# A change to a kernel

A Trainium2 kernel in raw Bass. Each change is traced through the code before it is run; then its result is given, and at the end why.

## The inputs

From the reference program:

~~~python
kernel_name = 'mk_hybrid_d1_jaxref_r8_ed8d17'
~~~

The reference program's inputs, by name, type and shape:

~~~text
L0_attn_a_hidden_states: float32 [2, 2048, 128]
L0_attn_a_Wq: float32 [1024, 128]
L0_attn_a_bq: float32 [1024]
L0_attn_a_Wk: float32 [1024, 128]
L0_attn_a_bk: float32 [1024]
L0_attn_a_Wv: float32 [1024, 128]
L0_attn_a_bv: float32 [1024]
L0_attn_a_Wo: float32 [128, 1024]
L0_attn_a_bo: float32 [128]
L0_attn_b_W: float32 [128, 384]
L0_ffn_w_router: float32 [128, 8]
L0_ffn_w1: float32 [8, 128, 512]
L0_ffn_b1: float32 [8, 512]
L0_ffn_w2: float32 [8, 512, 128]
L0_ffn_b2: float32 [8, 128]
~~~

## The kernel

This version passes the check below. Parts that the changes do not touch are left out, as marked.

~~~python
from contextlib import ExitStack
import concourse.bass as bass
from concourse import mybir
F32 = mybir.dt.float32
U32 = mybir.dt.uint32
I32 = mybir.dt.int32
F32R = mybir.dt.float32r
ALU = mybir.AluOpType
ACT = mybir.ActivationFunctionType
AX_X = mybir.AxisListType.X
P = 128
BATCH, SEQ, HID = 2, 2048, 128
TILES = BATCH * SEQ // P
SB_TILES = 4
SB = SB_TILES * P
NSB = TILES // SB_TILES
SB_PER_BATCH = NSB // BATCH
EPS = 1e-5
# ... lines 19 to 25 stand in the diff
GROUP = 2 * P
GROUPS = TILES * P * TOPK // GROUP + EXPERTS
BLOCKS = TILES * P // GROUP
XBLOCKS = (EXPERTS - 1) * BLOCKS + GROUPS
# ... lines 30 to 32 left out
BTILES = SEQ // P
START = 1
# ... lines 35 to 37 left out
    def sb(self, name, shape, dt=F32):
        return self.ctx.enter_context(self.nc.sbuf_tensor(name, shape, dt))
# ... lines 40 to 43 left out
class Chain:
    def __init__(self, eng, sem):
        self.eng, self.sem, self.base, self.n = eng, sem, 0, 0
    def enter(self, start, i, per):
        self.base, self.n = start + i * per, 0
# ... lines 49 to 53 left out
    def link(self, ins):
        self.mark(ins)
        self.wait()
def stand_alone(eng, s):
    eng.sem_inc(s.s_passed, 1)
NORM = "chain var std xn tp"
ROUTE = NORM + " xs lg sh ex both cnt slot total"
EXPERT = "t xT xl w1 w2 h gelu y yT z yo"
# ... lines 62 to 68 stand in the diff
    "last": "chain sum",
}
def window_constants(nc, pool, s):
    nc.gpsimd.memset(s.masks[:, :, :], 0.0).then_inc(s.s_mask, 1)
# ... lines 73 to 83 left out
    nc.gpsimd.memset(s.V[:, :, :, :, :], 1.0)
# ... lines 85 to 92 left out
def combine(nc, ch, s, got, gathered, i):
    ch.eng.wait_ge(gathered[i * SB_TILES // PART], 16 * TOPK * PART)
    for r in range(TOPK):
        for t in range(i * SB_TILES, (i + 1) * SB_TILES):
            ins = nc.vector.scalar_tensor_tensor(s.x[:, t, :], got[:, t, r, :], s.pick[:, t, r:r + 1],
                                                 s.x[:, t, :], ALU.mult, ALU.add)
        ch.link(ins)
def norm_stage(nc, sems, tag, s, first=False, router=False, collect=False):
    split = router and not s.split
    with ExitStack() as ctx:
# ... lines 103 to 107 left out
        tp = m.psum(f"tp{tag}", [P, 2, SB])
        S = s.signals[f"norm{tag}"]
        if router:
            xs = m.sb(f"xs{tag}", [P, 2, SB])
# ... lines 112 to 123 left out
            lg = m.psum(f"lg{tag}", [P, 2, SB])
            cnt = m.psum(f"cnt{tag}", [P, 2, SB])
# ... lines 126 to 137 left out
        if split:
            @block.sync
            def _(sp):
                for to, of in s.late:
                    sp.dma_start(to, of).then_inc(s.s_late, 16)
        @block.vector
        def _(dve):
            ch = Chain(dve, S["chain"])
            wide = [P, SB_TILES, EXPERTS]
            copy = nc.vector.tensor_copy
            def statistics(i):
# ... lines 149 to 155 left out
                ch.link(ins)
                me, mo, ve, vo = (stats[:, r, k] for k in (1, 4, 2, 5))
                ch.mark(nc.vector.tensor_tensor(tmp[:, 0, r], me, mo, ALU.add))
                ch.mark(nc.vector.tensor_tensor(tmp[:, 1, r], me, mo, ALU.subtract))
                ch.link(nc.vector.tensor_tensor(tmp[:, 2, r], ve, vo, ALU.add))
                ch.mark(nc.vector.tensor_scalar(mean[:, r], tmp[:, 0, r], 0.5, None, ALU.mult))
                ch.link(nc.vector.scalar_tensor_tensor(tmp[:, 3, r], tmp[:, 1, r], 0.25, tmp[:, 1, r],
                                                       ALU.mult, ALU.mult))
                ch.link(nc.vector.scalar_tensor_tensor(tmp[:, 4, r], tmp[:, 2, r], 1.0 / HID, tmp[:, 3, r],
                                                       ALU.mult, ALU.add))
                nc.vector.tensor_scalar(tmp[:, 5, r], tmp[:, 4, r], EPS, None, ALU.add).then_inc(S["var"], 1)
            def normalise(i):
                r = tiles(i)
                dve.wait_ge(S["std"], START + i + 1)
                ch.link(nc.vector.reciprocal(rstd[:, r], tmp[:, 0, r]))
                if not router and i >= 2:
                    dve.wait_ge(S["tp"], START + i - 1)
                for k in range(SB_TILES):
                    t = i * SB_TILES + k
                    ins = nc.vector.tensor_scalar(normalised(i)[:, k, :], s.x[:, t, :], mean[:, t:t + 1],
                                                  rstd[:, t:t + 1], ALU.subtract, ALU.mult)
                ins.then_inc(S["xn"], 1)
            def shift(i):
# ... lines 179 to 181 left out
                ch.link(nc.vector.tensor_reduce(red[:, 0, r], logits, AX_X, ALU.max))
                nc.vector.tensor_tensor(sh[:, r, :], logits, red[:, 0, r].unsqueeze(2).to_broadcast(wide),
                                        ALU.subtract).then_inc(S["sh"], 1)
            def choose(i):
                r = tiles(i)
                dve.wait_ge(S["ex"], START + i + 1)
                ch.link(nc.vector.tensor_reduce(red[:, 1, r], ex[:, r, :], AX_X, ALU.add))
                ch.link(nc.vector.reciprocal(red[:, 2, r], red[:, 1, r]))
                ch.link(nc.vector.tensor_tensor(pr[:, r, :], ex[:, r, :],
                                                red[:, 2, r].unsqueeze(2).to_broadcast(wide), ALU.mult))
                for t in range(r.start, r.stop):
                    ins = nc.vector.max(top[:, t, :], pr[:, t, :])
                ch.link(ins)
# ... lines 195 to 197 left out
                ch.link(copy(s.pick[:, r, :], top[:, r, 0:TOPK]))
                ch.link(copy(tf[:, r, :], ti[:, r, :]))
                for k in range(TOPK):
                    ch.mark(nc.vector.tensor_tensor(hot[:, k, r, :], s.iota[:, :].unsqueeze(1).to_broadcast(wide),
                                                    tf[:, r, k:k + 1].to_broadcast(wide), ALU.is_equal))
                ch.wait()
                ch.link(nc.vector.tensor_tensor(both[:, r, :], hot[:, 0, r, :], hot[:, 1, r, :], ALU.add))
                for t in range(r.start, r.stop):
                    ch.link(nc.vector.tensor_tensor(acc[:, t + 1, :], acc[:, t, :], both[:, t, :], ALU.add))
                dve.sem_inc(S["both"], 1)
            def assign(i):
# ... lines 209 to 211 left out
                ch.link(nc.vector.tensor_tensor(place[:, r, :], before,
                                                s.base[:, :].unsqueeze(1).to_broadcast(wide), ALU.add))
# ... lines 214 to 217 left out
                copy(s.slot[:, :, r], slotf[:, :, r]).then_inc(S["slot"], 1)
            def groups():
                dve.wait_ge(S["total"], START + 1)
                ch.link(nc.vector.tensor_scalar(fewi[:, 0, :], cnt[:, 0, 0:EXPERTS], float(GROUP - 1), None, ALU.add))
                ch.link(nc.vector.tensor_scalar(fewi[:, 1, :], fewi[:, 0, :], GROUP.bit_length() - 1, None,
                                                ALU.logical_shift_right))
                ch.link(copy(few[:, 0, :], fewi[:, 1, :]))
                a, step = 0, 1
                while step < EXPERTS:
                    ch.mark(copy(few[:, a + 1, 0:step], few[:, a, 0:step]))
                    ch.link(nc.vector.tensor_tensor(few[:, a + 1, step:], few[:, a, step:],
                                                    few[:, a, 0:EXPERTS - step], ALU.add))
                    a, step = a + 1, 2 * step
                shape = [P, GROUPS, EXPERTS]
                ch.mark(nc.vector.tensor_scalar(few[:, 4, :], few[:, 0, :], -1.0, float(BLOCKS), ALU.mult, ALU.add))
                ch.link(nc.vector.tensor_tensor(past[:, :, :], s.groupno[:, :].unsqueeze(2).to_broadcast(shape),
                                                few[:, a, :].unsqueeze(1).to_broadcast(shape), ALU.is_ge))
                ch.mark(nc.vector.tensor_reduce(emf[:, 0, :], past[:, :, 0:EXPERTS - 1], AX_X, ALU.add))
                ch.link(nc.vector.tensor_tensor(skip[:, :, :], past[:, :, :],
                                                few[:, 4, :].unsqueeze(1).to_broadcast(shape), ALU.mult))
                ch.link(nc.vector.tensor_reduce(emf[:, 1, :], skip[:, :, 0:EXPERTS - 1], AX_X, ALU.add))
                ch.link(nc.vector.tensor_tensor(emf[:, 2, :], emf[:, 1, :], s.groupno[:, :], ALU.add))
                ch.mark(copy(s.emap[:, :], emf[:, 0, :]))
                ch.mark(copy(s.gmap[:, :], emf[:, 2, :]))
                ch.link(nc.vector.tensor_tensor(few[:, 5, :], few[:, a, :], few[:, 0, :], ALU.subtract))
                ch.link(nc.vector.scalar_tensor_tensor(few[:, 6, :], few[:, 5, :], float(GROUP), s.base[:, :],
                                                       ALU.mult, ALU.subtract))
                ch.link(nc.vector.tensor_tensor(
                    picked[:, :, :, :].rearrange("p k t e -> p (k t) e"), hot[:, :, :, :].rearrange("p k t e -> p (k t) e"),
                    few[:, 6, :].unsqueeze(1).to_broadcast([P, TOPK * TILES, EXPERTS]), ALU.mult))
                ch.link(nc.vector.tensor_reduce(yslotf[:, :, :], picked[:, :, :, :], AX_X, ALU.add))
                ch.link(nc.vector.tensor_tensor(yslotf[:, :, :], yslotf[:, :, :], slotf[:, :, :], ALU.add))
                ch.mark(copy(s.yslot[:, :, :], yslotf[:, :, :]))
            if router:
                ch.link(nc.vector.memset(acc[:, 0, :], 0.0))
            for i in range(NSB + 2):
                if router and 0 <= i - 2 < NSB:
                    shift(i - 2)
                if i < NSB:
                    statistics(i)
                if 0 <= i - 1 < NSB:
                    normalise(i - 1)
                if router and 0 <= i - 2 < NSB:
# ... lines 261 to 270 left out
        def _(act):
            if first:
                act.wait_ge(s.s_wqkvo, 64)
                for w, high in ((s.wq, s.wqh), (s.wk, s.wkh)):
                    nc.scalar.copy(high[:, :, :], w[:, :, :]).then_inc(S["high"], 1)
            for i in range(NSB + 2):
                if router and 0 <= i - 2 < NSB:
# ... lines 278 to 280 left out
                if i < NSB:
                    act.wait_ge(S["var"], START + i + 1)
                    nc.scalar.activation(tmp[:, 0, tiles(i)], tmp[:, 5, tiles(i)], ACT.Sqrt).then_inc(S["std"], 1)
                if 0 <= i - 1 < NSB:
                    act.wait_ge(S["tp"], START + i)
                    if router:
                        if i >= 3:
                            act.wait_ge(S["lg"], START + i - 2)
                        nc.scalar.copy(xs[:, (i - 1) % 2, :], tp[:, (i - 1) % 2, :]).then_inc(S["xs"], 1)
                    else:
                        nc.scalar.copy(s.xT[:, (i - 1) * SB:i * SB], tp[:, (i - 1) % 2, :]).then_inc(S["xT"], 1)
            if split:
                act.wait_ge(s.s_late, 48)
                for e in range(EXPERTS):
                    nc.scalar.copy(s.w1h[:, e, :], s.w1[:, e, :]).then_inc(S["high"], 1)
        @block.tensor
        def _(pe):
# ... lines 298 to 300 left out
            def count(i):
# ... lines 302 to 307 left out
                nc.tensor.matmul(to, s.ones[:, :], acc[:, tiles(i), :].rearrange("p t e -> p (t e)"),
                                 start=False, stop=True).then_inc(S["cnt"], 1)
            for i in range(NSB + 1):
                if i < NSB:
# ... lines 312 to 314 left out
                    for t in range(SB_TILES):
                        ins = nc.tensor.transpose(tp[:, i % 2, t * P:(t + 1) * P], normalised(i)[:, t, :],
                                                  s.ident[:, :])
                    ins.then_inc(S["tp"], 1)
                    if router:
# ... lines 320 to 322 left out
                        for t in range(SB_TILES):
                            ins = nc.tensor.matmul(lg[:, i % 2, t * EXPERTS:(t + 1) * EXPERTS],
                                                   xs[:, i % 2, t * P:(t + 1) * P], s.w_router[:, :],
# ... lines 326 to 329 left out
            if router:
                pe.wait_ge(S["slot"], START + NSB - 1)
                nc.tensor.matmul(cnt[:, 0, 0:EXPERTS], s.ones[:, :], acc[:, TILES, :], start=True,
# ... lines 333 to 356 left out
def window_stage(nc, sems, s):
    with ExitStack() as ctx:
        m = Memory(nc, ctx)
        xs = m.sb("xs", [P, SB])
        xh, xl = (m.sb(n, [P, 2, SB], F32R) for n in ("xh", "xl"))
        Q = [m.sb(n, [P, QBUF, SB], F32R) for n in ("Qh", "Ql")]
        sums = m.sb("sums", [P, 2, SB])
        K, V, masks, mask = s.K, s.V, s.masks, s.mask
        lin, rot = s.lin, s.rot
# ... lines 366 to 373 stand in the diff
        ps = m.psum("ps", [P, 2, SB])
        pt = m.psum("pt", [P, 2, 2, 2, P])
        po = m.psum("po", [P, 2, SB])
        pout = m.psum("pout", [P, SB_TILES, P])
        S = s.signals["window"]
# ... lines 379 to 383 left out
        def pos(sb):
            return bass.ts(sb % SB_PER_BATCH, SB)
        @block.tensor
        def _(pe):
            def project(high, low, c, sb):
                for n, (w, x) in enumerate(((high, xh), (high, xl), (low, xh))):
                    ins = nc.tensor.matmul(pj[:, :], w[:, c, :], x[:, bass.ds(sb % 2, 1), :].rearrange("p o t -> p (o t)"),
                                           start=(n == 0), stop=(n == 2))
                return ins
# ... lines 393 to 399 stand in the diff
                project(s.wkh, s.wkl, c, sb).then_inc(S["k_ps"], 1)
            def project_v(v, c):
                pe.wait_ge(S["k_sb"], START + v + 1)
                for t in range(SB_TILES):
                    ins = nc.tensor.matmul(pj[:, t * P:(t + 1) * P], xs[:, t * P:(t + 1) * P], s.wv[:, c, :],
                                           start=True, stop=True)
                ins.then_inc(S["v_ps"], 1)
            def scores(c, b, u, G, first=False):
# ... lines 408 to 410 left out
                for h in range(2):
                    if not first:
                        pe.wait_ge(S["max"], START + 2 * G - 1 + h)
                    r = slice(h * HD, (h + 1) * HD)
# ... lines 415 to 418 left out
            def transposes(b, G, first=False):
                pe.wait_ge(S["p"], START + 2 * G + 2)
                if not first:
                    pe.wait_ge(S["pt"], START + G - 1)
                for h in range(2):
                    for kb in range(2):
                        ins = nc.tensor.transpose(pt[:, b % 2, h, kb, :], sc[:, b % 2, h, kb * P:(kb + 1) * P],
                                                  s.ident[:, :])
                ins.then_inc(S["t"], 1)
            def values(c, b, u, G):
                pe.wait_ge(S["pt"], START + G + 1)
                if b == 0:
# ... lines 431 to 448 stand in the diff
            def project_out(u, c, sb):
# ... lines 450 to 464 stand in the diff
                project_q(v, v, 0, head=True)
                project_k(v, v, 0)
                project_v(v, v)
# ... lines 468 to 470 left out
            with pe.Fori(0, NSB) as sb:
                for c in range(CHUNKS):
                    u, v, vc, vsb = units(sb, c)
                    for b in range(SB_TILES):
                        G = SB_TILES * u + b
                        if b < 2:
                            scores(c, b + 2, u, G + 2)
                        else:
# ... lines 479 to 485 stand in the diff
                        if b == 3:
                            project_v(v, vc)
                        values(c, b, u, G)
                        if b == 1:
                            if vc == 0:
# ... lines 491 to 505 stand in the diff
                    act.wait_ge(S["pv"], START + G - 1)
                nc.scalar.copy(pT[:, b % 2, :, :, :], pt[:, b % 2, :, :, :]).then_inc(S["pt"], 1)
            def read_q(v, c, v0=False):
# ... lines 509 to 511 left out
                nc.scalar.activation(lin[:, 0, :], pj[:, :], ACT.Identity, bias=s.bq[:, c:c + 1]).then_inc(S["q_sb"], 1)
            def read_k(v, c, v0=False):
# ... lines 514 to 516 left out
                nc.scalar.activation(lin[:, 1, :], pj[:, :], ACT.Identity, bias=s.bk[:, c:c + 1]).then_inc(S["k_sb"], 1)
            def high(v, c, which):
                act.wait_ge(S["k_sum" if which else "q_sum"], START + v + 1)
                if which:
                    act.wait_ge(S["k_prev"], START + v + 1)
                to = K[0][:, c, P:] if which else Q[0][:, c % QBUF, :]
                nc.scalar.copy(to, sums[:, which, :]).then_inc(S["k_high" if which else "q_high"], 1)
# ... lines 524 to 533 stand in the diff
                read_q(v, v, v0=(v == 0))
                read_k(v, v, v0=(v == 0))
# ... lines 536 to 555 stand in the diff
                            high(v, vc, 0)
                        if b == 3 and c == 2:
                            act.wait_ge(S["k_ps"], START + CHUNKS * sb)
# ... lines 559 to 565 stand in the diff
            def maxima(c, b, G, first=False):
                dve.wait_ge(S["s"], START + G + 1)
                if not first:
                    dve.wait_ge(S["t"], START + G - 1)
                stand_alone(dve, s)
                for h in range(2):
                    nc.vector.tensor_tensor_reduce(sc[:, b % 2, h, :], ps[:, h, 0:2 * P],
                                                   (mask0 if b == 0 else mask)[:, :], -float(HD) ** -0.5, 3e38,
                                                   ALU.add, ALU.min, mx[:, b % 2, h:h + 1]).then_inc(S["max"], 1)
            def turn(v, sb, which, src, w0):
# ... lines 576 to 578 left out
                stand_alone(dve, s)
                nc.vector.stream_shuffle(rot[:, which, :], lin[:, which, :], swap).then_inc(
                    S["q_sh" if which == 0 else "k_sh"], 1)
                nc.vector.tensor_tensor(lin[:, which, :], lin[:, which, :], s.cos[:, pos(sb)], ALU.mult).then_inc(
                    S["q_cos" if which == 0 else "k_cos"], 1)
            def low(v, c, which):
                dve.wait_ge(S["k_high" if which else "q_high"], START + v + 1)
                to, high = (x[:, c, P:] if which else x[:, c % QBUF, :] for x in ((K if which else Q)[1], (K if which else Q)[0]))
                nc.vector.tensor_tensor(to, sums[:, which, :], high.bitcast(F32), ALU.subtract).then_inc(
                    S["k_rdy" if which else "q_rdy"], 1)
# ... lines 589 to 612 stand in the diff
                turn(v, 0, 0, "q_sb", v == 0)
                turn(v, 0, 1, "k_sb", v == 0)
                keep_v(v, v)
                if v == 0:
                    low(0, 0, 0)
                    low(0, 0, 1)
            maxima(0, 0, 0, first=True)
            maxima(0, 1, 1, first=True)
            start = ch.base + ch.n
            with dve.Fori(0, NSB) as sb:
                ch.enter(start, sb, 2 * CHUNKS + 1)
                for c in range(CHUNKS):
                    u, v, vc, vsb = units(sb, c)
                    for b in range(SB_TILES):
                        G = SB_TILES * u + b
                        if b == 2 and c == CHUNKS - 1:
                            ch.link(nc.vector.tensor_copy(mask0[:, :], masks[:, (sb + 1) % SB_PER_BATCH, :]))
                        maxima(c, (b + 2) % SB_TILES, G + 2)
                        if b == 1:
                            low(u + 1, (c + 1) % CHUNKS, 1)
                        if b == 0:
                            low(u + 1, (c + 1) % CHUNKS, 0)
                        if b == 2:
                            turn(v, vsb, 0, "q_sb", False)
# ... lines 637 to 646 stand in the diff
            sp.wait_ge(s.s_zero, 1)
            part = s.xg.rearrange("(n j) (r p) d -> n p (j r) d", n=ZERO_DMAS, p=P)
            for n in range(ZERO_DMAS):
                sp.dma_start(part[n], s.zeros[:, :].unsqueeze(1).to_broadcast(
                    [P, XBLOCKS // ZERO_DMAS * GROUP // P, HID])).then_inc(s.s_zeroed, 16)
            sp.wait_ge(s.s_zeroed, 16 * ZERO_DMAS)
        @block.gpsimd
        def _(pool):
            ch = Chain(pool, S["pool"])
            pool.sem_inc(S["k_rdy"], CHUNKS)
            def low_x(sb):
                pool.wait_ge(S["xh"], START + sb + 1)
                stand_alone(pool, s)
# ... lines 660 to 666 stand in the diff
                stand_alone(pool, s)
                nc.gpsimd.tensor_tensor(rot[:, which, :], rot[:, which, :], s.sin[:, pos(sb)], ALU.mult).then_inc(S["pool"], 1)
                ch.n += 1
                ch.wait()
                pool.wait_ge(S["q_cos" if which == 0 else "k_cos"], START + v + 1)
                pool.wait_ge(S["k_rdy" if which else "q_rdy"], START + v + (CHUNKS if which else 0))
# ... lines 673 to 680 stand in the diff
                nc.gpsimd.tensor_copy(K[1][:, c, 0:P], K[1][:, c, SB:]).then_inc(S["k_prev"], 1)
# ... lines 682 to 687 stand in the diff
            for v in range(2):
                unit(v, v, 0)
            start = ch.base + ch.n
            with pool.Fori(0, NSB) as sb:
                ch.enter(start, sb, 2 * CHUNKS)
                for c in range(CHUNKS):
                    u, v, vc, vsb = units(sb, c)
                    if vc == 0:
                        pool.wait_ge(S["v_ps"], START + CHUNKS * (sb + 1))
                        stand_alone(pool, s)
# ... lines 698 to 704 stand in the diff
        xt = m.sb(f"xt{tag}", [P, 4, GROUP // P, P])
        xh, xl = (m.sb(f"{n}{tag}", [P, 2, GROUP], F32R) for n in ("xh", "xl"))
        w1s = m.sb(f"w1s{tag}", [P, 2, 2, FFN], F32R)
# ... lines 708 to 711 left out
        px = m.psum(f"px{tag}", [P, SB])
        ph = m.psum(f"ph{tag}", [P, 2, HCHUNKS, GROUP])
        py = m.psum(f"py{tag}", [P, 2, SB])
        pz = m.psum(f"pz{tag}", [P, SB])
        S = s.signals[f"experts{tag}"]
# ... lines 717 to 751 left out
        def _(sp):
            def fetch(g, k):
                sp.dma_start(xt[:, k, :, :], rows(s.xg, g)).then_inc(load[k], 16)
            def body(jj, k, gs):
                j = STEP * jj + k
                if not outside(jj, k, STEP):
                    sp.wait_ge(S["t"], START + j + 1)
                    fetch(gs[STEP], k)
                if not outside(jj, k, -1):
                    sp.wait_ge(S["yo"], START + j)
                    store(j - 1, k + 1)
            def store(j, k):
                sp.dma_start(rows(s.yg, j), yo[:, k % 2, :, :]).then_inc(stored[k % 2], 16)
            for k in range(STEP):
                fetch(place(sp, k), k)
            turns(sp, body)
            sp.wait_ge(S["yo"], START + GROUPS)
            store(GROUPS - 1, GROUPS - 1)
            for k in range(2):
                sp.wait_ge(stored[k], 16 * (GROUPS // 2))
        @block.tensor
        def _(pe):
            def turn(j, k, nth):
                pe.wait_ge(load[k % STEP], 16 * nth)
                for r in range(GROUP // P):
                    ins = nc.tensor.transpose(px[:, r * P:(r + 1) * P], xt[:, k % STEP, r, :], s.ident[:, :])
# ... lines 778 to 786 left out
            def turn_back(j, k):
                pe.wait_ge(S["yT"], START + j + 1)
                for r in range(GROUP // P):
                    ins = nc.tensor.transpose(pz[:, r * P:(r + 1) * P], yT[:, k % 2, r * P:(r + 1) * P], s.ident[:, :])
# ... lines 791 to 820 left out
        def _(act):
            def read(j, k):
                act.wait_ge(S["t"], START + j + 1)
                nc.scalar.copy(xh[:, k % 2, :], px[:, 0:GROUP]).then_inc(S["xT"], 1)
            def gelu(j, k, e):
                act.wait_ge(S["h"], START + j + 1)
                for i in range(HCHUNKS):
                    nc.scalar.activation(hT[:, k % 2, i, :], ph[:, k % 2, i, :], ACT.Gelu_apprx_tanh,
                                         bias=s.b1[:, bass.ds(e * HCHUNKS + i, 1)]).then_inc(S["gelu"], 1)
            def body(jj, k, es):
# ... lines 831 to 841 left out
                nc.scalar.activation(yT[:, k % 2, :], py[:, k % 2, 0:GROUP], ACT.Identity,
                                     bias=s.b2[:, bass.ds(es[0], 1)]).then_inc(S["yT"], 1)
# ... lines 844 to 886 left out
def full_stage(nc, sems, s):
    AHEAD = 7
    UBUF = AHEAD + 3
    with ExitStack() as ctx:
# ... lines 891 to 894 left out
        V = m.sb("bV", [P, BTILES, HID + 1])
# ... lines 896 to 899 left out
        pT = m.sb("bpT", [P, 2, 4, P])
# ... lines 901 to 904 left out
        pt = m.psum("bpt", [P, 2, 4, P])
        po = m.psum("bpo", [P, 2, SB])
        S = s.signals["full"]
# ... lines 908 to 914 left out
        def _(pe):
            pe.wait_ge(s.s_late, 48)
            with pe.Fori(0, BATCH) as b:
# ... lines 918 to 937 left out
                def scores(g):
                    i, c, k0, n = chunk[g]
                    if g >= 2:
                        pe.wait_ge(S["copy"], START + NCH * b + g - 1)
                    nc.tensor.matmul(ps[:, g % 2, 0:n * P], qT[:, i * P:(i + 1) * P], kT[:, k0 * P:(k0 + n) * P],
                                     start=True, stop=True).then_inc(S["s"], 1)
                def turn(g):
                    i, c, k0, n = chunk[g]
                    pe.wait_ge(S["p"], START + NCH * b + g + 1)
                    pe.wait_ge(S["pt"], START + NCH * b + max(g - 1, 0))
# ... lines 948 to 950 left out
                def values(g):
                    i, c, k0, n = chunk[g]
                    pe.wait_ge(S["pt"], START + NCH * b + g + 1)
# ... lines 954 to 958 left out
                    ins.then_inc(S["pv"], 1)
# ... lines 960 to 962 left out
                for g in range(NCH):
# ... lines 964 to 969 left out
                    if c == 0 and i > 0:
                        pe.wait_ge(S["pre_sb"], START + (BTILES - 1) * b + max(i - 2, 0))
                        nc.tensor.matmul(pp[:, i % 2, 0:HID + 1], s.ones[:, :], V[:, i - 1, :], start=True,
# ... lines 973 to 975 left out
        def _(act):
            with act.Fori(0, BATCH) as b:
                for a in range(8):
                    act.wait_ge(S["proj"], START + 12 * b + a + 1)
                    if a == 0:
                        act.wait_ge(S["pv"], START + NCH * b)
                    sl = slice(a % 4 * SB, (a % 4 + 1) * SB)
                    if a < 4:
                        ins = nc.scalar.copy(kT[:, sl], pp[:, a % 2, :])
# ... lines 985 to 987 left out
                def copy(g):
                    i, c, k0, n = chunk[g]
                    act.wait_ge(S["s"], START + NCH * b + g + 1)
                    if g >= UBUF:
                        act.wait_ge(S["t"], START + NCH * b + g - UBUF + 1)
                    nc.scalar.copy(U[:, g % UBUF, 0:n * P], ps[:, g % 2, 0:n * P]).then_inc(S["copy"], 1)
                def exponentials(g):
                    i, c, k0, n = chunk[g]
                    bias = st[:, i % UBUF, 1:2]
                    if c == 0:
                        act.wait_ge(S["bias"], START + BTILES * b + i + 1)
                        nc.scalar.activation(st[:, i % UBUF, 2:3], s.ones[:, 0:1], ACT.Exp, scale=-MASKED,
                                             bias=bias).then_inc(S["w0"], 1)
                    sl = U[:, g % UBUF, 0:n * P]
                    nc.scalar.activation(sl, sl, ACT.Exp, scale=-MASKED, bias=bias).then_inc(S["p"], 1)
                def read(g):
                    n = chunk[g][3]
                    act.wait_ge(S["t"], START + NCH * b + g + 1)
                    if g >= 2:
                        act.wait_ge(S["pv"], START + NCH * b + g - 1)
                    nc.scalar.copy(pT[:, g % 2, 0:n, :], pt[:, g % 2, 0:n, :]).then_inc(S["pt"], 1)
                for g in range(AHEAD - 1):
                    copy(g)
                exponentials(0)
                for g in range(NCH):
                    if g + AHEAD - 1 < NCH:
                        copy(g + AHEAD - 1)
# ... lines 1015 to 1018 left out
        def _(dve):
            ch = Chain(dve, S["chain"])
            nc.vector.memset(V[:, :, HID:], 1.0)
            dve.wait_ge(S["tri"], START + 2)
            with dve.Fori(0, BATCH) as b:
                ch.enter(0, b, MARKS)
                dve.wait_ge(S["proj"], START + 12 * b)
                nc.vector.tensor_copy(xs[:, :], s.xT[:, bass.ts(b, SEQ)]).then_inc(S["xs"], 1)
                for a in range(8, 12):
                    dve.wait_ge(S["proj"], START + 12 * b + a + 1)
                    if a == 8:
                        dve.wait_ge(S["pv"], START + NCH * b)
                        dve.wait_ge(S["pre"], START + (BTILES - 1) * b)
                    g = a % 4 * SB_TILES
                    nc.vector.tensor_copy(V[:, g:g + SB_TILES, 0:HID],
                                          pp[:, a % 2, :].rearrange("p (t d) -> p t d", t=SB_TILES)).then_inc(S["v"], 1)
                def take(g):
# ... lines 1036 to 1038 left out
                    dve.wait_ge(S["copy"], START + NCH * b + g + 1)
                    to = U[:, g % UBUF, 0:n * P]
                    if c == 0:
                        ch.link(nc.vector.tensor_tensor(to[:, 0:P], to[:, 0:P], tri[:, :], ALU.mult))
# ... lines 1043 to 1045 left out
                    if c == len(chunks[i]) - 1:
                        ch.wait()
                        ch.link(nc.vector.tensor_reduce(st[:, i % UBUF, 0:1], mn[:, i % UBUF, 0:c + 1], AX_X, ALU.min))
                        nc.vector.tensor_scalar(st[:, i % UBUF, 1:2], st[:, i % UBUF, 0:1], MASKED, None,
                                                ALU.mult).then_inc(S["bias"], 1)
                def finish(i):
                    if i > 0:
# ... lines 1053 to 1055 left out
                        else:
                            nc.vector.tensor_tensor(pre[:, :], pre[:, :], pp[:, i % 2, 0:HID + 1],
                                                    ALU.add).then_inc(S["pre_sb"], 1)
                        dve.wait_ge(S["pre_sb"], START + (BTILES - 1) * b + i)
                    dve.wait_ge(S["pv"], START + NCH * b + first[i + 1])
                    if i > 0:
                        dve.wait_ge(S["w0"], START + BTILES * b + i + 1)
                        ins = nc.vector.scalar_tensor_tensor(oo[:, :], pre[:, :], st[:, i % UBUF, 2:3],
                                                             po[:, i % 2, 0:HID + 1], ALU.mult, ALU.add)
                    else:
                        ins = nc.vector.tensor_copy(oo[:, :], po[:, 0, 0:HID + 1])
                    ins.then_inc(S["o"], 1)
                    dve.wait_ge(S["o"], START + BTILES * b + i + 1)
                    ch.link(nc.vector.reciprocal(st[:, i % UBUF, 3:4], oo[:, HID:]))
                    own = s.x[:, b * BTILES + i, :]
                    ch.mark(nc.vector.scalar_tensor_tensor(own, oo[:, 0:HID], st[:, i % UBUF, 3:4], own,
                                                           ALU.mult, ALU.add))
# ... lines 1073 to 1091 left out
def bass_hybrid(nc, hidden, wq, wk, wv, wo, bq, bk, bv, bo4, wb, w_router, w1, b1, w2, b2, cos, sin, out):
    with ExitStack() as ctx:
# ... lines 1094 to 1106 left out
        s.before = m.sb("before", [P, P])
# ... lines 1108 to 1110 left out
        s.b1 = m.sb("b1", [P, EXPERTS * HCHUNKS])
        s.b2 = m.sb("b2", [P, EXPERTS])
        s.w_router = m.sb("w_router", [P, EXPERTS])
        s.wb = m.sb("wb", [P, 3 * HID])
# ... lines 1115 to 1128 stand in the diff
            a = Memory(nc, actx)
            s.wv, s.wo = (a.sb(n, [P, CHUNKS, P]) for n in ("wv", "wo"))
            s.wqh, s.wql, s.wkh, s.wkl = (a.sb(n, [P, CHUNKS, P], F32R) for n in ("wqh", "wql", "wkh", "wkl"))
# ... lines 1132 to 1138 stand in the diff
            number = a.sb("number", [P, GROUPS], I32)
            s.cos, s.sin = (a.sb(n, [P, SEQ]) for n in ("cos", "sin"))
            tokens = hidden.rearrange("b (t p) d -> p (b t) d", p=P)
            with nc.Block() as block:
                @block.sync
                def _(sp):
                    for i in range(NSB):
                        r = slice(i * SB_TILES, (i + 1) * SB_TILES)
# ... lines 1147 to 1152 stand in the diff
                    for of_stage in s.signals.values():
                        for signal in of_stage.values():
                            pe.sem_inc(signal, START)
                @block.scalar
                def _(act):
                    for to, of in ((s.wq, wq), (s.wk, wk), (s.wv, wv), (s.wo, wo)):
                        act.dma_start(to[:, :, :], of).then_inc(s.s_wqkvo, 16)
                    for to, of in small:
                        act.dma_start(to[:, :], of).then_inc(s.s_small, 16)
                @block.gpsimd
                def _(pool):
                    nc.gpsimd.memset(s.ident[:, :], 0.0).then_inc(s.s_const, 1)
                    pool.wait_ge(s.s_const, 1)
                    nc.gpsimd.affine_select(out=s.ident[:, :], in_=s.ident[:, :], compare_op=ALU.not_equal,
# ... lines 1167 to 1175 left out
                def _(dve):
                    nc.vector.memset(s.zeros[:, :], 0.0).then_inc(s.s_zero, 1)
                    nc.vector.memset(s.ones[:, :], 1.0)
# ... lines 1179 to 1197 left out
def last_stage(nc, sems, s, out, s_out):
    with ExitStack() as ctx:
# ... lines 1200 to 1202 left out
        S = s.signals["last"]
# ... lines 1204 to 1209 left out
        def _(dve):
            ch = Chain(dve, S["chain"])
            for i in range(NSB):
                combine(nc, ch, s, got, gathered, i)
                dve.sem_inc(S["sum"], 1)
        @block.sync
        def _(sp):
            for i in range(NSB):
                sp.wait_ge(S["sum"], START + i + 1)
                r = slice(i * SB_TILES, (i + 1) * SB_TILES)
                sp.dma_start(tokens[:, r, :], s.x[:, r, :]).then_inc(s_out, 16)
            sp.wait_ge(s_out, 16 * NSB)
def kernel(**inputs):
    import numpy as _np
# ... lines 1224 to 1226 left out
    a = {k.removeprefix("L0_"): _np.asarray(v) for k, v in inputs.items()}
    w = _np.arange(P)
    feature = (w // HD) * HD + (w % HD) // 32 * 16 + _np.where(w % 32 < 16, w % 16, HD // 2 + w % 16)
    rows = (_np.arange(CHUNKS)[:, None] * P + feature[None, :]).reshape(-1)
    def transposed(x):
        return x.T.reshape(HID, CHUNKS, P)
    inv = (_np.float32(1.0) / _np.float32(10000.0) ** (_np.arange(0, HD, 2, dtype=_np.float32) / _np.float32(HD)))
    angle = (_np.arange(SEQ, dtype=_np.float32)[None, :] * inv.astype(_np.float32)[feature % 32][:, None])
    sign = _np.where(w % 32 < 16, -1.0, 1.0)[:, None]
    arrays = {
        "hidden": a["attn_a_hidden_states"],
# ... lines 1238 to 1244 stand in the diff
        "sin": (sign * _np.sin(angle.astype(_np.float64))).astype(_np.float32),
    }
    arrays = {f"in_{k}": _np.ascontiguousarray(v) for k, v in arrays.items()}
# ... lines 1248 to 1253 left out
~~~

## The check

Each version is built for the chip and then run in the instruction-level simulator with its race detector on. The run must end, and the outputs must be finite and agree with the reference within bounds. A version can fail by a data race, a semaphore race, a deadlock, NaN or inf, wrong values, a read of memory that it has not written, or a refusal by the build. The simulator fills memory that was never written with NaN and refuses most reads of bytes that still belong to an earlier tile.

## Change 1, to the kernel above

~~~diff
--- before.py
+++ after.py
@@ -19,7 +19,6 @@
 HEADS, HD = 16, 64
 CHUNKS = HEADS * HD // P
 QBUF = 4
-VCOLS = HD + 1
 NEG = -1e30
 EXPERTS, FFN, TOPK = 8, 512, 2
 HCHUNKS = FFN // P
@@ -62,7 +61,7 @@
 SIGNALS = {
     "norm0": NORM + " xT high",
     "window": "xs xh xl q_ps k_ps v_ps q_sb k_sb v_sb q_sh k_sh q_cos k_cos q_sum k_sum q_high k_high q_rdy k_rdy "
-              "k_prev v_prev s max p t pt pv norm oT oT_sb out res chain pool",
+              "k_prev v_prev s max p t pt pv rs rb r r_sb norm out res chain pool",
     "norm1": ROUTE + " high", "experts1": EXPERT,
     "norm2": NORM + " xT", "full": "xs proj qk v s copy u bias p w0 t pt pv pre pre_sb o chain tri",
     "norm3": ROUTE, "experts3": EXPERT,
@@ -366,8 +365,9 @@
         sc = m.sb("sc", [P, 2, 2, 2 * P])
         mx = m.sb("mx", [P, 2, 2])
         pT = m.sb("pT", [P, 2, 2, 2, P])
-        rs = m.sb("rs", [P, 4])
-        on = m.sb("on", [P, SB_TILES, P])
+        ls, rs = (m.sb(n, [P, 2, SB_TILES, 2]) for n in ("ls", "rs"))
+        rb = m.sb("rb", [P, SB_TILES, 2, HD])
+        rT = m.sb("rT", [P, SB])
         oT = m.sb("oT", [P, SB])
         mask0 = m.sb("mask0", [P, 2 * P])
         pj = m.psum("pj", [P, SB])
@@ -393,7 +393,7 @@
             def project_q(v, c, sb, head=False):
                 pe.wait_ge(S["v_sb"], START + v + CHUNKS)
                 if not head:
-                    pe.wait_ge(S["oT_sb"], START + v - 1)
+                    pe.wait_ge(S["r_sb"], START + v - 1)
                 project(s.wqh, s.wql, c, sb).then_inc(S["q_ps"], 1)
             def project_k(v, c, sb):
                 pe.wait_ge(S["q_sb"], START + v + 1)
@@ -431,18 +431,19 @@
                     pe.wait_ge(S["v_sb"], START + u + 1 + CHUNKS)
                     pe.wait_ge(S["v_prev"], START + u + 1)
                 if b == 0:
-                    pe.wait_ge(S["norm"], START + 2 * u)
-                for h in range(2):
-                    for kb in range(2):
-                        ins = nc.tensor.matmul(po[:, b // 2, (b % 2 * 2 + h) * VCOLS:(b % 2 * 2 + h + 1) * VCOLS], pT[:, b % 2, h, kb, :], V[:, c, b + kb, h, :],
-                                               start=(kb == 0), stop=(kb == 1))
+                    pe.wait_ge(S["norm"], START + u)
+                for kb in range(2):
+                    for h in range(2):
+                        ins = nc.tensor.matmul(po[h * HD:(h + 1) * HD, c % 2, b * P:(b + 1) * P], V[:, c, b + kb, h, :],
+                                               pT[:, b % 2, h, kb, :], start=(kb == 0), stop=(kb == 1))
                 ins.then_inc(S["pv"], 1)
-            def turn_out(u):
-                pe.wait_ge(S["norm"], START + 2 * u + 2)
+            def turn_sums(u):
+                pe.wait_ge(S["rb"], START + u + 2)
                 pe.wait_ge(S["v_sb"], START + u + 3 + CHUNKS)
                 for t in range(SB_TILES):
-                    ins = nc.tensor.transpose(pj[:, t * P:(t + 1) * P], on[:, t, :], s.ident[:, :])
-                ins.then_inc(S["oT"], 1)
+                    ins = nc.tensor.transpose(pj[:, t * P:(t + 1) * P],
+                                              rb[:, t, :, :].rearrange("p h d -> p (h d)"), s.ident[:, :])
+                ins.then_inc(S["r"], 1)
             def start_out():
                 nc.tensor.matmul(pout[:, :, :].rearrange("p a b -> p (a b)"), s.ones[0:1, :], s.bo4[0:1, :],
                                  start=True, stop=False, skip_group_check=True)
@@ -450,15 +451,16 @@
                 if c == 0:
                     pe.wait_ge(S["res"], START + sb + 1)
                     start_out()
-                pe.wait_ge(S["oT_sb"], START + u + 2)
+                pe.wait_ge(S["norm"], START + u + 2)
                 for t in range(SB_TILES):
                     ins = nc.tensor.matmul(pout[:, t, :], oT[:, t * P:(t + 1) * P], s.wo[:, c, :],
                                            start=False, stop=(c == CHUNKS - 1), skip_group_check=True)
                 ins.then_inc(S["out"], 1)
             pe.wait_ge(s.s_wqkvo, 64)
             pe.wait_ge(s.s_small, 16 * s.n_small)
-            pe.sem_inc(S["oT"], CHUNKS - 1)
+            pe.sem_inc(S["r"], CHUNKS - 1)
             start_out()
+            nc.tensor.matmul(po[:, 1, :], s.ones[0:1, :], s.bo4[0:1, :], start=True, stop=True)
             pe.wait_ge(S["xs"], START + 1)
             pe.wait_ge(S["xl"], START + 1)
             for v in range(2):
@@ -479,7 +481,7 @@
                             scores((c + 1) % CHUNKS, b - 2, u + 1, G + 2)
                         transposes((b + 1) % SB_TILES, G + 1)
                         if b == 0:
-                            turn_out(u - 1)
+                            turn_sums(u - 1)
                         if b == 2:
                             project_out(u - 1, (c - 1) % CHUNKS, sb)
                             project_k(v, vc, vsb)
@@ -491,15 +493,16 @@
                                 pe.wait_ge(S["xs"], START + vsb + 1)
                                 pe.wait_ge(S["xl"], START + vsb + 1)
                             project_q(v, vc, vsb)
-            turn_out(CHUNKS * NSB - 1)
+            turn_sums(CHUNKS * NSB - 1)
             project_out(CHUNKS * NSB - 1, CHUNKS - 1, NSB - 1)
         @block.scalar
         def _(act):
-            def probabilities(b, G):
+            def probabilities(c, b, G):
                 act.wait_ge(S["max"], START + 2 * G + 2)
                 for h in range(2):
                     nc.scalar.activation(sc[:, b % 2, h, :], sc[:, b % 2, h, :], ACT.Exp, scale=-1.0,
-                                         bias=mx[:, b % 2, h:h + 1]).then_inc(S["p"], 1)
+                                         bias=mx[:, b % 2, h:h + 1],
+                                         accum_out=ls[:, c % 2, b, h:h + 1]).then_inc(S["p"], 1)
             def read_pt(b, G, first=False):
                 act.wait_ge(S["t"], START + G + 1)
                 if not first:
@@ -524,10 +527,10 @@
             def high_x(sb):
                 nc.scalar.copy(xh[:, bass.ds(sb % 2, 1), :].rearrange("p o t -> p (o t)"),
                                s.xT[:, bass.ts(sb % NSB, SB)]).then_inc(S["xh"], 1)
-            def read_out(u, c):
-                act.wait_ge(S["oT"], START + u + 1 + CHUNKS)
-                act.wait_ge(S["out"], START + u + 1)
-                nc.scalar.activation(oT[:, :], pj[:, :], ACT.Identity, bias=s.bv[:, c:c + 1]).then_inc(S["oT_sb"], 1)
+            def read_sums(u):
+                act.wait_ge(S["r"], START + u + 1 + CHUNKS)
+                act.wait_ge(S["norm"], START + u + 1)
+                nc.scalar.copy(rT[:, :], pj[:, :]).then_inc(S["r_sb"], 1)
             act.wait_ge(s.s_small, 16 * s.n_small)
             high_x(0)
             for v in range(2):
@@ -536,20 +539,20 @@
                 high(v, v, 0)
                 if v == 0:
                     high(0, 0, 1)
-            probabilities(0, 0)
-            probabilities(1, 1)
+            probabilities(0, 0, 0)
+            probabilities(0, 1, 1)
             read_pt(0, 0, first=True)
             with act.Fori(0, NSB) as sb:
                 for c in range(CHUNKS):
                     u, v, vc, vsb = units(sb, c)
                     for b in range(SB_TILES):
                         G = SB_TILES * u + b
-                        probabilities((b + 2) % SB_TILES, G + 2)
+                        probabilities((c + (b + 2) // SB_TILES) % CHUNKS, (b + 2) % SB_TILES, G + 2)
                         read_pt((b + 1) % SB_TILES, G + 1)
                         if b == 0:
                             high(u + 1, (c + 1) % CHUNKS, 1)
                         if b == 0:
-                            read_out(u - 1, (c - 1) % CHUNKS)
+                            read_sums(u - 1)
                         if b == 1:
                             read_q(v, vc)
                         if b == 3:
@@ -559,7 +562,7 @@
                             high_x(sb + 1)
                         if b == 2:
                             read_k(v, vc)
-            read_out(CHUNKS * NSB - 1, CHUNKS - 1)
+            read_sums(CHUNKS * NSB - 1)
         @block.vector
         def _(dve):
             ch = Chain(dve, S["chain"])
@@ -589,24 +592,24 @@
             def keep_v(v, c):
                 dve.wait_ge(S["v_ps"], START + v + 1)
                 dve.wait_ge(S["v_prev"], START + v + 1)
-                nc.vector.tensor_copy(V[:, c, 1:, :, 0:HD],
-                                      pj[:, :].rearrange("p (t h d) -> p t h d", t=SB_TILES, h=2)).then_inc(S["v_sb"], 1)
-            def normalise(u, b, G):
-                dve.wait_ge(S["pv"], START + G + 1)
-                pair = po[:, b // 2, 0:4 * VCOLS].rearrange("p (a d) -> p a d", a=4)
-                ch.link(nc.vector.reciprocal(rs[:, :], pair[:, :, HD]))
-                if b == 1:
-                    dve.wait_ge(S["oT"], START + u + CHUNKS)
-                nc.vector.tensor_tensor(
-                    on[:, b - 1:b + 1, :].rearrange("p a (h d) -> p (a h) d", h=2),
-                    pair[:, :, 0:HD],
-                    rs[:, :].unsqueeze(2).to_broadcast([P, 4, HD]), ALU.mult).then_inc(S["norm"], 1)
+                nc.vector.tensor_tensor(V[:, c, 1:, :, :].rearrange("p t h d -> p t (h d)"),
+                                        pj[:, :].rearrange("p (t d) -> p t d", t=SB_TILES),
+                                        s.bv[:, c, :].unsqueeze(1).to_broadcast([P, SB_TILES, P]),
+                                        ALU.add).then_inc(S["v_sb"], 1)
+            def invert(u, c):
+                dve.wait_ge(S["p"], START + 2 * SB_TILES * (u + 1))
+                nc.vector.reciprocal(rs[:, c % 2, :, :], ls[:, c % 2, :, :]).then_inc(S["rs"], 1)
+            def normalise(u, c):
+                dve.wait_ge(S["pv"], START + SB_TILES * (u + 1))
+                dve.wait_ge(S["out"], START + u + 1)
+                dve.wait_ge(S["r_sb"], START + u + 2)
+                nc.vector.tensor_tensor(oT[:, :], po[:, c % 2, :], rT[:, :], ALU.mult).then_inc(S["norm"], 1)
             def add_out(sb):
                 dve.wait_ge(S["out"], START + CHUNKS * sb + 1)
                 own = s.padded[:, bass.ts(sb, SB_TILES), :]
                 nc.vector.tensor_tensor(own, own, pout[:, :, :], ALU.add).then_inc(S["res"], 1)
-            dve.wait_ge(s.s_rope, 32)
-            ch.link(nc.vector.memset(on[:, :, :], 0.0))
+            dve.wait_ge(s.s_rope, 48)
+            nc.vector.memset(rb[:, :, :, :], 1.0).then_inc(S["rb"], 1)
             dve.sem_inc(S["v_sb"], CHUNKS)
             ch.link(nc.vector.tensor_copy(mask0[:, :], masks[:, 0, :]))
             for v in range(2):
@@ -637,10 +640,13 @@
                             turn(v, vsb, 1, "k_sb", False)
                         if b == 3:
                             keep_v(v, vc)
-                        if b % 2 == 1:
-                            normalise(u, b, G)
+                        if b == 1:
+                            normalise(u - 1, (c - 1) % CHUNKS)
+                        if b == 2:
+                            invert(u, c)
                         if c == 0 and b == 3:
                             add_out(sb)
+            normalise(CHUNKS * NSB - 1, CHUNKS - 1)
             add_out(NSB)
         @block.sync
         def _(sp):
@@ -660,7 +666,7 @@
                 half = [x[:, bass.ds(sb % 2, 1), :].rearrange("p o t -> p (o t)") for x in (xh, xl)]
                 nc.gpsimd.tensor_tensor(half[1], s.xT[:, bass.ts(sb % NSB, SB)], half[0].bitcast(F32),
                                         ALU.subtract).then_inc(S["xl"], 1)
-            pool.wait_ge(s.s_rope, 32)
+            pool.wait_ge(s.s_rope, 48)
             nc.gpsimd.tensor_copy(xs[:, :], s.xT[:, 0:SB]).then_inc(S["xs"], 1)
             def rotate(v, c, sb, which):
                 pool.wait_ge(S["q_sh" if which == 0 else "k_sh"], START + v + 1)
@@ -673,8 +679,14 @@
                 stand_alone(pool, s)
                 nc.gpsimd.tensor_tensor(sums[:, which, :], lin[:, which, :], rot[:, which, :], ALU.add).then_inc(
                     S["k_sum" if which else "q_sum"], 1)
-            def unit(v, c, sb):
-                pool.wait_ge(S["oT"], START + v + 1)
+            def spread(u, c):
+                pool.wait_ge(S["rs"], START + u + 1)
+                pool.wait_ge(S["r"], START + CHUNKS + u)
+                stand_alone(pool, s)
+                nc.gpsimd.tensor_copy(rb[:, :, :, :], rs[:, c % 2, :, :].unsqueeze(3).to_broadcast(
+                    [P, SB_TILES, 2, HD])).then_inc(S["rb"], 1)
+            def unit(v, c, sb, spreads=False):
+                pool.wait_ge(S["r"], START + v + 1)
                 pool.wait_ge(S["k_rdy"], START + v + CHUNKS)
                 stand_alone(pool, s)
                 nc.gpsimd.tensor_copy(K[0][:, c, 0:P], K[0][:, c, SB:])
@@ -682,6 +694,8 @@
                 pool.wait_ge(S["v_sb"], START + v + CHUNKS)
                 stand_alone(pool, s)
                 nc.gpsimd.tensor_copy(V[:, c, 0, :, :], V[:, c, SB_TILES, :, :]).then_inc(S["v_prev"], 1)
+                if spreads:
+                    spread(v - 2, (c - 2) % CHUNKS)
                 rotate(v, c, sb, 0)
                 rotate(v, c, sb, 1)
             low_x(0)
@@ -698,7 +712,7 @@
                         nc.gpsimd.tensor_copy(xs[:, :], s.xT[:, bass.ts((sb + 1) % NSB, SB)]).then_inc(S["xs"], 1)
                     if c == 3:
                         low_x(sb + 1)
-                    unit(v, vc, vsb)
+                    unit(v, vc, vsb, spreads=True)
 def expert_stage(nc, sems, tag, s):
     with ExitStack() as ctx:
         m = Memory(nc, ctx)
@@ -1115,14 +1129,14 @@
         s.ident = m.sb("ident", [P, P])
         s.ones = m.sb("ones", [P, P])
         s.iota = m.sb("iota", [P, EXPERTS])
-        s.bq, s.bk, s.bv = (m.sb(n, [P, CHUNKS]) for n in ("bq", "bk", "bv"))
+        s.bq, s.bk = (m.sb(n, [P, CHUNKS]) for n in ("bq", "bk"))
         s.bo4 = m.sb("bo4", [1, SB])
         s.s_x = [m.sem(f"s_x{i}") for i in range(NSB // 2)]
         s.s_const, s.s_small, s.s_wqkvo, s.s_rope, s.s_late, s_out = (
             m.sem(n) for n in "s_const s_small s_wqkvo s_rope s_late s_out".split())
         s.s_passed = m.sem("s_passed")
         s.signals = {stage: {n: m.sem(f"{stage}_{n}") for n in names.split()} for stage, names in SIGNALS.items()}
-        small = [(s.bq, bq), (s.bk, bk), (s.bv, bv), (s.bo4, bo4), (s.b1, b1), (s.b2, b2), (s.w_router, w_router)]
+        small = [(s.bq, bq), (s.bk, bk), (s.bo4, bo4), (s.b1, b1), (s.b2, b2), (s.w_router, w_router)]
         s.n_small = len(small)
         s.s_zero, s.s_zeroed, s.s_count, s.s_mask = (m.sem(n) for n in ("s_zero", "s_zeroed", "s_count", "s_mask"))
         with ExitStack() as actx:
@@ -1132,7 +1146,8 @@
             s.lin, s.rot = (a.sb(n, [P, 2, SB]) for n in ("lin", "rot"))
             s.wq, s.wk = (x[:, :, :].rearrange("p a (b c) -> p (a b) c", c=P) for x in (s.lin, s.rot))
             s.K = [a.sb(n, [P, CHUNKS, P + SB], F32R) for n in ("Kh", "Kl")]
-            s.V = a.sb("V", [P, CHUNKS, 1 + SB_TILES, 2, VCOLS])
+            s.V = a.sb("V", [P, CHUNKS, 1 + SB_TILES, 2, HD])
+            s.bv = a.sb("bv", [P, CHUNKS, P])
             s.mask = a.sb("mask", [P, 2 * P])
             s.masks = a.sb("masks", [P, SB_PER_BATCH, 2 * P])
             s.zeros = a.sb("zeros", [P, HID])
@@ -1147,6 +1162,7 @@
                         sp.dma_start(s.x[:, r, :], tokens[:, r, :]).then_inc(s.s_x[i // 2], 16)
                     for to, of in ((s.cos, cos), (s.sin, sin)):
                         sp.dma_start(to[:, :], of).then_inc(s.s_rope, 16)
+                    sp.dma_start(s.bv[:, :, :], bv.unsqueeze(0).to_broadcast([P, CHUNKS, P])).then_inc(s.s_rope, 16)
                     sp.dma_start(s.wb[:, :], wb).then_inc(s.s_late, 16)
                 @block.tensor
                 def _(pe):
@@ -1238,7 +1254,7 @@
         "wq": transposed(a["attn_a_Wq"][rows]), "wk": transposed(a["attn_a_Wk"][rows]),
         "wv": transposed(a["attn_a_Wv"]), "wo": a["attn_a_Wo"].T.reshape(CHUNKS, P, HID).transpose(1, 0, 2),
         "bq": a["attn_a_bq"][rows].reshape(CHUNKS, P).T, "bk": a["attn_a_bk"][rows].reshape(CHUNKS, P).T,
-        "bv": a["attn_a_bv"].reshape(CHUNKS, P).T, "bo4": _np.tile(a["attn_a_bo"], SB_TILES)[None, :],
+        "bv": a["attn_a_bv"].reshape(CHUNKS, P), "bo4": _np.tile(a["attn_a_bo"], SB_TILES)[None, :],
         "wb": a["attn_b_W"], "w_router": a["ffn_w_router"], "w1": a["ffn_w1"],
         "b1": a["ffn_b1"].reshape(EXPERTS * HCHUNKS, P).T, "w2": a["ffn_w2"], "b2": a["ffn_b2"].T,
         "cos": _np.cos(angle.astype(_np.float64)).astype(_np.float32),
~~~

### Trace

1. Hunks in order.
 - `VCOLS` goes.
 - Window signals lose `oT oT_sb` and gain `rs rb r r_sb`.
 - SBUF: `ls`, `rs` `[P,2,4,2]`, `rb` `[P,4,2,64]`, `rT` `[P,512]` replace the old `rs` and `on`.
 - `project_q` waits on `r_sb`.
 - `values` writes `po[h*HD:.., c % 2, b*P:..]`; `turn_out` becomes `turn_sums`, writing `pj` from `rb`.
 - `project_out` waits on `norm`; a matmul fills `po[:, 1, :]`.
 - ScalarE: `accum_out` into `ls`; `read_out` becomes `read_sums`, writing `rT`.
 - VectorE: `keep_v` adds `s.bv`; `invert` is new; `normalise` is rewritten and called once per chunk, plus once after the loop; the `on` memset with its link becomes an `rb` memset.
 - Pool: `spread` is added, and `unit` waits on `r`.
 - Setup: `s.bv` is `[P, CHUNKS, P]`, loaded on `s_rope` (32 to 48); `V` is 64 wide; the host `bv` is not transposed.

2. Is the new `po` layout legal? Output is 64 partitions by 128 columns, starting at 0 or 64, inside one 2 KiB bank. `start=(kb == 0)` for h=0 clears bits in quadrants 0-1, and for h=1 in quadrants 2-3. The Trainium skill's PSUM page puts the zero region at bank × written quadrants, so interleaved heads do not clear each other. Each block b finishes both kb before the next b starts; clearing leaves the data. Closed.

3. Can `values` overwrite a bank still being read? `pe.wait_ge(S["norm"], START + u)`. `normalise(-1)` brings norm to START+1 and `normalise(u)` to START+u+2, so START+u means `normalise(u-2)`, the last reader of bank c%2. For u=0 no wait is needed on bank 0; for u=1, START+1 covers the read of the primed bank 1. Closed.

4. Are `oT` and `rT` safe? `normalise(u)` waits `out` START+u+1, and `project_out(-1)` brings out to START+1, so it waits for `project_out(u-1)`. It waits `r_sb` START+u+2, which `read_sums(u)` supplies. `read_sums(u)` waits `norm` START+u+1, which is `normalise(u-1)`, the last `rT` reader. `normalise` has one PSUM input (`po`) and one SBUF input (`rT`), which is legal. Closed.

5. Are `r` and `rb` counted correctly? `pe.sem_inc(S["r"], CHUNKS - 1)` gives START+7; `turn_sums(-1)` gives START+8, which `read_sums(-1)` requires. The `rb` memset gives START+1, required by `turn_sums(-1)`. `spread(u)` gives START+u+2, required by `turn_sums(u)`. `spread(u)` waits `r` START+8+u, meaning `turn_sums(u-1)` has read `rb`. Closed.

6. Is `pj` still handed over? `turn_sums(u)` waits `v_sb` START+u+3+8, which is `keep_v(u+2)`. `project_q(v)` waits `r_sb` START+v-1 = START+u+1 with v=u+2, which is `read_sums(u-1)`. Closed by those waits.

7. `ls`: `invert(u)` waits `p` START+8(u+1), the value after block 4u+3. The next write to that slot, `probabilities` for u+2, is issued in turn u+1 at b=2. By then ScalarE has passed `read_sums(u)` at b=0, which follows `r`, `rb`, `rs` and hence `invert(u)`. `rs` is read by `spread(u)`; before `invert(u+2)`, VectorE has passed `normalise(u)`, whose `r_sb` wait follows that spread. No race.

8. Do within-turn waits cycle? In turn u, VectorE `normalise(u-1)` at b=1 needs ScalarE `read_sums(u-1)` at b=0, which needs PE `turn_sums(u-1)` at b=0, which needs Pool `spread(u-1)` from the previous turn. `project_out(u-1)` at b=2 needs `normalise(u-1)` at b=1. `invert(u)` at b=2 needs `p` for block 4u+3, whose maxima were issued at b=1. No cycle here.

9. `unit` waits `r` START+v+1. With `r` = START+9+w after `turn_sums(w)`, that is w = v-8. PE issued `values(v-8)` earlier, and its matmuls complete in program order, so the old K and V chunk has been used. Closed.

10. `s.bv`: the DMA writes all 128 partitions and increments `s_rope` by 16; with cos and sin the total is 48. VectorE waits `s.s_rope, 48` before `keep_v`. The bias is in V's free dimension, `(h d)` order, matching the untransposed host rows. After softmax weighting by sums over the same keys, adding it to V is equivalent to adding it to the output. Net SBUF growth is about 6 KiB; the total cannot be formed.

11. Chain counts. `enter` sets `self.base, self.n = start + i * per, 0`, so `per` must equal the marks made in each trip. Pool: `ch.enter(start, sb, 2 * CHUNKS)`, and `rotate` does `ch.n += 1` twice per unit, 16 per trip. `spread` increments `rb`, not `pool`. Correct.

12. VectorE has `ch.enter(start, sb, 2 * CHUNKS + 1)` = 17 per trip, and the diff leaves this line alone. Which marks made 17 before? The old `normalise` had `ch.link(nc.vector.reciprocal(rs[:, :], ...))` and was called at `b % 2 == 1`, twice per chunk, giving 16; the `mask0` copy gave 1. So 17 is fully accounted for, leaving no room for a link in the omitted lines of `turn`.

13. What remains after the change? `invert` uses `.then_inc(S["rs"], 1)` and the new `normalise` uses `.then_inc(S["norm"], 1)`; neither touches `ch`. `low`, `keep_v`, `maxima` and `add_out` do not either. One mark per trip is left: `ch.link(nc.vector.tensor_copy(mask0...))` at c=7, b=2.

14. By hand. Before the loop the one remaining link is the `mask0` copy, so `start` = 1 and chain = START+1. Trip sb=0: base = 1, the link raises chain to START+2 and waits for base+n = 2, which passes. Trip sb=1: base = 1+17 = 18, the link raises chain to START+3, then waits for the count 19. Nothing else increments the window `chain`. `Chain.wait` itself is left out, but `base` plus `n` is the only state it has to wait by, and the old 17 matches that exactly.

15. Consequence: VectorE stops at sb=1, c=7, b=2, before `maxima` of block G+2. ScalarE then waits on `max`, PE on `p`, and Pool on `q_sh` or `rs`. No engine can release VectorE. It occurs on every schedule, since it is a shortage of 16 increments. Trip sb=0 and most of sb=1 run without a fault by steps 2 to 10.

16. Weighing: the new data path and its handshakes hold, and no earlier race, illegal operand or unwritten read was found. The stale per-trip count of 17 against one real mark is certain. The forecast is a hang in the second trip of the window loop.

Verdict before the run: it deadlocks (chance of passing: 4 in 100).

### Result

The version deadlocked.

~~~text
DeadlockException: Deadlock detected!
simulate(): machine quiescent with 15 timeline(s) still parked — deadlock:
  Core 0: DVE waits for an instruction of its own.
  The program has branches, so an instruction said to be still to come may never run.
  Core 0: DVE is stuck at I-3074 (RegisterAlu, just before kernel.py:575): window_chain (Sem152) is 4 and must be >= 20. DVE I-3061 (TensorCopy, kernel.py:632) adds 1 on each pass of its loop, and DVE is stuck in that loop at I-3074.
  Core 0: PE is stuck at I-1815 (Matmult, kernel.py:416): window_max (Sem140) is 129 and must be >= 130. DVE I-12952 (ISA, kernel.py:575) adds 1 on each pass of its loop, and DVE is stuck in that loop at I-3074; 63 more instructions would add to it.
  Core 0: PL is stuck at I-3539 (EventSemaphore,
~~~

## Trying a fix

Steps 12 to 14 found it. In trip `sb=1`, `window_chain` is 4: START, the pre-loop `mask0` link and one link per trip. The stale stride of 17 makes DVE demand START+18+1 = 20. PE, short one `window_max`, waits on DVE. The message is cut after PL.

~~~diff
--- before.py
+++ after.py
@@ -624,5 +624,5 @@
             start = ch.base + ch.n
             with dve.Fori(0, NSB) as sb:
-                ch.enter(start, sb, 2 * CHUNKS + 1)
+                ch.enter(start, sb, 1)
                 for c in range(CHUNKS):
                     u, v, vc, vsb = units(sb, c)
~~~

With stride 1, trip `sb` waits for START + 1 + sb + 1, exactly what the `mask0` links have then supplied. Pool still makes 16 marks per trip, so its `2 * CHUNKS` stays. No buffer grows. The risk is what the hang hid: later trips, the final `normalise` and the output comparison. The closing handshakes count out by hand: `spread`, `turn_sums` and `read_sums` all reach u=63. A pass is likely. Chance of passing: 90 in 100.

The patched version passed the check.

The run confirms that stride 1 cures the fault: VectorE's wait asks for the marks that each trip really makes, and the later trips, the final `normalise` and the output comparison pass in the simulator. The patched version was not run on a chip. The patch gives up no overlap and no part of the change; the wait after the `mask0` copy stays. Pool's `2 * CHUNKS` rightly stays.

## Why change 1 failed

The rule is that `per` equals the marks made in one trip. It comes from `enter`, which sets the base to `start + i * per`. Before the change, two `reciprocal` links in each chunk and the `mask0` link kept VectorE's stride true.

A chip would hang too (not run). The wait can never be met, and the Trainium skill's page on debugging hangs lists unsatisfiable semaphore waits as a cause of a hang.

The trace in hindsight. The forecast of a hang was right, and steps 12 to 14 decided it. One clause of step 15 is false: it has PE waiting on `p`, but the message has PE waiting on `max`, in `scores` for block 65, which PE issues before the transposes of block 64 that would wait on `p`. Two of the deciding steps leaned on left-out lines: step 14 on the body of `Chain.wait`, and step 12 on the unprinted start of `turn`. The message settles both, since its two numbers for the chain leave room for no other mark. The count on `max` shows that the maxima ran through block 63 before the stop; the patched version bears out the remaining handshakes in the simulator.

To carry over. When a change adds marks to a counted chain inside a loop or takes marks off it, recount the marks made in one trip and compare them with the per-trip stride given to `enter`. Work out the wait of the second trip, because the first passes with any stride.
